# A change to a kernel

A Trainium2 kernel in raw Bass. Each change is traced through the code before it is run; then its result is given, and at the end why.

## The inputs

The reference program's inputs, by name, type and shape:

~~~text
x: float32 [128, 64, 128]
ctx_1024: float32 [128, 64, 128]
mask_BxS2_ff1: float32 [128, 64]
mask_BxS2_bk0: bool [128, 64]
g_xattn: float32 [4]
g_ffn: float32 [4]
L0_xattn_Wq: float32 [1024, 128]
L0_xattn_Wk: float32 [256, 128]
L0_xattn_Wv: float32 [256, 128]
L0_xattn_Wo: float32 [128, 1024]
L0_ffn_W_qkv: float32 [128, 384]
L0_ffn_b_qkv: float32 [384]
L0_ffn_W_gate: float32 [128, 8]
L0_ffn_b_gate: float32 [8]
L0_ffn_W_experts: float32 [8, 128, 128]
L0_ffn_b_experts: float32 [8, 128]
L1_xattn_Wq: float32 [128, 128]
L1_xattn_bq: float32 [128]
L1_xattn_Wk: float32 [128, 128]
L1_xattn_bk: float32 [128]
L1_xattn_Wv: float32 [128, 128]
L1_xattn_bv: float32 [128]
L1_xattn_Wo: float32 [128, 128]
L1_xattn_bo: float32 [128]
L1_ffn_sg: float32 [352, 128]
L1_ffn_su: float32 [352, 128]
L1_ffn_sd: float32 [128, 352]
L1_ffn_rg: float32 [7, 352, 128]
L1_ffn_ru: float32 [7, 352, 128]
L1_ffn_rd: float32 [7, 128, 352]
L1_ffn_wr: float32 [7, 128]
L1_ffn_rb: float32 [7]
L2_xattn_rms_scale: float32 [128]
L2_xattn_q_w: float32 [4, 128, 32]
L2_xattn_kv_w: float32 [2, 1, 128, 32]
L2_xattn_out_w: float32 [4, 32, 128]
L2_ffn_Wr: float32 [128, 8]
L2_ffn_br: float32 [8]
L2_ffn_W1: float32 [8, 128, 512]
L2_ffn_W2: float32 [8, 512, 128]
L3_xattn_Wq: float32 [128, 1024]
L3_xattn_Wk: float32 [128, 1024]
L3_xattn_Wv: float32 [128, 1024]
L3_xattn_Wo: float32 [1024, 128]
L3_ffn_W_r: float32 [128, 128]
L3_ffn_W_k: float32 [128, 128]
L3_ffn_W_v: float32 [128, 128]
L3_ffn_mu_r: float32 [128]
L3_ffn_mu_k: float32 [128]
~~~

## The kernel

This version passes the check below. Parts that the changes do not touch are left out, as marked.

~~~python
# ... lines 1 to 3 stand in the diff
ALU = mybir.AluOpType
ACT = mybir.ActivationFunctionType
F32 = mybir.dt.float32
F32R = mybir.dt.float32r
U8 = mybir.dt.uint8
U32 = mybir.dt.uint32
BF16 = mybir.dt.bfloat16
AX_X = mybir.AxisListType.X
P = 128
B, S, D = 128, 64, 128
NT = B * S // P
GT = 256
TPG = GT // P
BPG = GT // S
NG = B * S // GT
PAIRS = NG // 2
LN_EPS = 1e-5
RMS_EPS = 1e-6
F32_MIN = -3.4028234663852886e38
E_F32 = 2.718281828459045
MASK_FILL = -2.3819763e38
I_FF, E_FF1 = 352, 7
FFN2, E_FF2 = 512, 8
E_FF0 = 8
ROPE_D = 32
CREDIT = 64
SMALL = [
    ("gates", 8), ("ident", 128),
    ("l0x_wq", 1024), ("l0x_wk", 256), ("l0x_wv", 256), ("l0x_wo", 1024),
# ... lines 33 to 42 left out
SMALL_AT, _n = {}, 0
for _name, _w in SMALL:
    SMALL_AT[_name] = (_n, _n + _w)
    _n += _w
SMALL_W = _n
LATE_AT = SMALL_AT["l0x_wq"][0]
FIRST_W = SMALL_AT["l0x_wo"][1]
LATE = ["l3x_wq", "l3x_wk", "l3x_wv", "l3x_wo"]
for _i, _name in enumerate(LATE):
    SMALL_AT[_name] = (LATE_AT + 1024 * _i, LATE_AT + 1024 * (_i + 1))
assert LATE_AT + 1024 * len(LATE) <= SMALL_AT["l1x_wq"][0]
# ... lines 54 to 63 left out
class Layer:
    def __init__(self, n, name, order, uses, body_banks, heads=0, scale=1.0, cross=False,
# ... lines 66 to 68 left out
        self.heads, self.scale, self.cross = heads, scale, cross
# ... lines 70 to 76 left out
    def use(self, item):
        return (self.front if item in self.front else self.body).index(item)
# ... lines 79 to 114 left out
        self.layer, self.pair, self.par = layer, pair, par
# ... lines 116 to 125 left out
        self.sem, self.per, self.base, n = sem, per, {}, self.credit
        for layer in layers:
# ... lines 128 to 131 left out
        per = self.per[g.layer.name]
# ... lines 133 to 136 left out
        self.sems, self.per, self.base, n = sems, per, {}, self.credit
        for layer in layers:
# ... lines 139 to 143 left out
        per = self.per[g.layer.name]
# ... lines 145 to 150 left out
    def bank(self, g, u):
        return self.slots[(g.par * self.uses + u) % len(self.slots)]
# ... lines 153 to 156 left out
def build(nc, x_in, ctx_in, ctxT_in, mask1_in, mask2_in, small_in, late_in, w1_in, w2_in, out):
    layers = make_layers()
    L0X, L0F, L1X, L1F, L2X, L2F, L3X, L3F = layers
    base = {b: CREDIT for b in range(8)}
    bank_base = []
    for layer in layers:
        bank_base.append(dict(base))
        layer.front_ring = Ring((4, 5), len(layer.front), dict(base))
        layer.body_ring = Ring(layer.body_banks, len(layer.body), dict(base))
        rings = [layer.front_ring, layer.body_ring]
        if layer.heads:
# ... lines 168 to 173 left out
    ctx = ExitStack()
    with ctx:
        def sb(name, shape, dt=F32):
            return ctx.enter_context(nc.sbuf_tensor(name, shape, dt))
        def step(name, **per):
            return Step(ctx.enter_context(nc.semaphore(name)), layers, per)
        def dma_step(name, **per):
            return DmaStep([ctx.enter_context(nc.semaphore(f"{name}{i}")) for i in range(2)], layers, per)
        ps = ctx.enter_context(nc.psum_tensor("ps", [P, 8, 512], F32))
# ... lines 183 to 216 left out
        with ExitStack() as shared:
            def sb_shared(name, shape):
                return shared.enter_context(nc.sbuf_tensor(name, shape, F32))
            arena_b = sb_shared("arena_b", [P, 8192])
            arena_a = sb_shared("arena_a", [P, 8192])
            probs = sb_shared("probs", [P, 2, TPG, 16 * S])
            pT = sb_shared("pT", [P, TPG, 8, P])
            oT = sb_shared("oT", [P, TPG, 8, P])
# ... lines 225 to 253 left out
        def w(name):
            a, b = SMALL_AT[name]
            return small[:, a:b]
        filled = [ctx.enter_context(nc.semaphore(f"filled{b}")) for b in range(8)]
        drained = [ctx.enter_context(nc.semaphore(f"drained{b}")) for b in range(8)]
# ... lines 259 to 276 left out
        s_rexp = step("s_rexp", l0f=1, l1f=1)
        s_acc = step("s_acc", l0f=12)
        s_act = step("s_act", l1f=24)
        s_mix = step("s_mix", l3f=6)
        s_relu = step("s_relu", l3f=1)
        s_upd = step("s_upd", l0f=2, l1x=2, l1f=1, l3f=1)
        s_xlo = step("s_xlo", l1f=1)
        s_rank = step("s_rank", l0f=1, l1f=1)
        s_res = step("s_res", l3x=2)
        def sem(name):
            return ctx.enter_context(nc.semaphore(name))
        m_iota, m_const, m_self = sem("m_iota"), sem("m_const"), sem("m_self")
        m_veps, m_rstd, m_xn, m_xt, m_xtev = sem("m_veps"), sem("m_rstd"), sem("m_xn"), sem("m_xt"), sem("m_xtev")
        m_logit, m_gin, m_top, m_exp = sem("m_logit"), sem("m_gin"), sem("m_top"), sem("m_exp")
        m_back = sem("m_back")
        m_got = [sem(f"m_got{i}") for i in range(2)]
        m_pick, m_count, m_place, m_scat, m_table = sem("m_pick"), sem("m_count"), sem("m_place"), sem("m_scat"), sem("m_table")
        m_x = [sem(f"m_x{i}") for i in range(XG)]
        m_w = [sem(f"m_w{i}") for i in range(4)]
        m_y = [sem(f"m_y{i}") for i in range(2)]
        m_tx, m_xhi, m_xlo, m_up, m_act = sem("m_tx"), sem("m_xhi"), sem("m_xlo"), sem("m_up"), sem("m_act")
# ... lines 298 to 303 stand in the diff
        s_m1 = ctx.enter_context(nc.semaphore("s_m1"))
        s_m2 = ctx.enter_context(nc.semaphore("s_m2"))
        s_w1 = ctx.enter_context(nc.semaphore("s_w1"))
        s_hi = ctx.enter_context(nc.semaphore("s_hi"))
        s_lo = ctx.enter_context(nc.semaphore("s_lo"))
        s_late = ctx.enter_context(nc.semaphore("s_late"))
        s_w2 = ctx.enter_context(nc.semaphore("s_w2"))
        s_const = ctx.enter_context(nc.semaphore("s_const"))
        s_zero = ctx.enter_context(nc.semaphore("s_zero"))
        s_tanh = ctx.enter_context(nc.semaphore("s_tanh"))
        s_mask = ctx.enter_context(nc.semaphore("s_mask"))
        s_onemu = ctx.enter_context(nc.semaphore("s_onemu"))
        s_scale = ctx.enter_context(nc.semaphore("s_scale"))
        s_out = ctx.enter_context(nc.semaphore("s_out"))
        s_ready = ctx.enter_context(nc.semaphore("s_ready"))
# ... lines 319 to 324 stand in the diff
            nc2 = 2 if layer is L0X else 8
            arena = arena_a[:, par * 4096:par * 4096 + BPG * nc2 * S]
            return arena.rearrange("p (b c k) -> p b c k", b=BPG, k=S)
        def k_spread(par):
            return arena_a[:, par * 4096:(par + 1) * 4096].rearrange("p (h t) -> p h t", h=16)
        def k_rope(par):
            return arena_b[:, par * 1024:(par + 1) * 1024].rearrange("p (b n) -> p b n", b=BPG)
        def v_small(par):
            return vsmall[:, par, :].rearrange("p (b c e) -> p b c e", b=BPG, e=16)
        def v_rope(par):
            return vsmall[:, par, 0:BPG * 64].rearrange("p (b e) -> p b e", b=BPG)
        def w1_expert(e):
            return w("l1f_shared") if e == 0 else w1_sb[:, (e - 1) * EXPERT1:e * EXPERT1]
        UP1, UP2 = 2 * I_FF, FFN2
        def as_r(ap):
            return ap.bitcast(F32R)
        def up_full(layer, e):
            return w1_expert(e)[:, 0:UP1] if layer is L1F else w2_sb[:, e * EXPERT2:e * EXPERT2 + UP2]
        def up_hi(layer, e):
            if layer is L1F:
                return parts_a[:, e * UP1:(e + 1) * UP1]
# ... lines 346 to 352 left out
        w1_sb = arena_b
        w2_sb = arena_a
        xT_chunk = qT[:, :, 0:4, :].rearrange("p a c t -> p a (c t)")
        xn_all = arena_b[:, :].rearrange("p (n d) -> p n d", d=D)
        def up_pair(e):
            return parts_b[:, bass.ds(e, 2 * UP2)]
        def mask_staged():
            return arena_b[:, 0:NT * S].rearrange("p (n k) -> p n k", k=S)
        def silu_buf(k):
            return kT[:, k % 2, :]
        def bank(b, n=512):
            return ps[:, b, 0:n]
# ... lines 365 to 381 left out
                for i in range(-2, first):
                    iteration(Group(layer, 0, 0).ahead(i))
                if layer is unrolled:
                    for i in range(first, NG - last):
                        iteration(Group(layer, 0, 0).ahead(i))
                    continue
                count = (NG - 2 - first) // 2
                with eng.Fori(0, count) as pair:
                    at = Group(layer, pair, 0).ahead(first)
                    iteration(at, whole=True)
                    iteration(at.ahead(1), whole=True)
                for i in range(first + 2 * count, NG - last):
                    iteration(Group(layer, 0, 0).ahead(i))
        block = ctx.enter_context(nc.Block())
        @block.sync
        def _(sp):
            for s in filled + drained:
                sp.sem_inc(s, CREDIT)
            for s in steps:
                sp.sem_inc(s.sem, s.credit)
            for s in (s_ctx, s_kspread):
# ... lines 403 to 411 stand in the diff
            out_v = out.rearrange("b s d -> (b s) d").rearrange("(n p) d -> p n d", p=P)
            sp.wait_ge(s_const, 3)
            spare = scr[E_FF2 * REGION:ROWS, :].rearrange("(p r) d -> p r d", p=P)
            for i in range(SPARE):
                a, b = 8 * i, min(8 * i + 8, 2 * TILES2)
                sp.dma_start(spare[:, a:b, :],
                             vsmall[:, :, :].rearrange("p a n -> p (a n)")[:, 0:(b - a) * D]
                             .rearrange("p (r d) -> p r d", d=D)).then_inc(m_spare, 16)
            def load_mask(dst, src, sem, n0, n1):
                src_v = src.rearrange("(n b) k -> b n k", b=2)
                for b in range(2):
                    sp.dma_start(dst[b * S:(b + 1) * S, :, :],
                                 src_v[b, n0:n1, :].partition_broadcast(S)).then_inc(sem, 16)
            def start(layer):
                if layer is L0F:
                    sp.wait_ge(s_zero, 2)
                    for b in L0X.body_banks:
                        sp.wait_ge(drained[b], bank_base[1][b])
                    load_mask(mask_staged(), mask1_in, s_m1, 0, NT)
                if layer is L1F:
                    for b in L1X.body_banks:
# ... lines 433 to 458 left out
                row = sp.value_load(table[0:1, 0, i:i + 1], min_val=0, max_val=ROWS - GT)
                sp.dma_start(xg[:, i % XG, :, :],
                             scr[bass.ds(row, GT), :].rearrange("(t p) d -> p t d", p=P)).then_inc(m_x[i % XG], 16)
            def load_weights(i):
                if i >= 4:
                    sp.wait_ge(m_up, 2 * (i - 4) + 2)
                e = sp.value_load(table[0:1, 1, i:i + 1], min_val=0, max_val=EXPERT2 * (E_FF2 - 1))
                sp.dma_start(wbuf[:, i % 4, :], up_pair(e)).then_inc(m_w[i % 4], 16)
            def store_tile(i):
                sp.wait_ge(m_out, i + 1)
                sp.dma_start(scr_y[i * GT:(i + 1) * GT, :].rearrange("(t p) d -> p t d", p=P),
                             acc[:, i % 2, :, :]).then_inc(m_y[i % 2], 16)
            def experts():
                sp.wait_ge(m_total, 1)
                sp.wait_ge(m_zero, 1)
                for e in range(E_FF2):
                    end = sp.value_load(ends[0:1, e:e + 1], min_val=0, max_val=E_FF2 * REGION - GT)
                    sp.dma_start(scr[bass.ds(end, GT), :].rearrange("(t p) d -> p t d", p=P),
                                 acc[:, 0, :, :]).then_inc(m_pad, 16)
                sp.wait_ge(m_pad, 16 * E_FF2)
                sp.wait_ge(m_spare, 16 * SPARE)
# ... lines 480 to 485 stand in the diff
                load_weights(1)
                load_weights(2)
                for i in range(TILES2):
                    if i + 2 < TILES2:
                        load_tile(i + 2)
                    if i + 3 < TILES2:
                        load_weights(i + 3)
                    if i >= 2:
                        store_tile(i - 2)
                store_tile(TILES2 - 2)
                store_tile(TILES2 - 1)
            traverse(sp, do, start, experts)
            sp.wait_ge(s_out, 16 * NG)
        @block.gpsimd
        def _(pool):
            pool.memset(neghalf[:, :], -0.5).then_inc(s_const, 1)
            pool.memset(e_base[:, :], E_F32).then_inc(s_const, 1)
            pool.memset(vsmall[:, :, :], 0.0).then_inc(s_const, 1)
            pool.iota(iota_d, [[1, P]], base=0, channel_multiplier=-1,
                      allow_small_or_imprecise_dtypes=True).then_inc(m_iota, 1)
            pool.iota(ebase[:, :], [[REGION, 8]], base=0, channel_multiplier=0,
# ... lines 507 to 512 left out
            def start(layer):
                if layer is L0F:
                    for b in L0X.body_banks:
                        pool.wait_ge(drained[b], bank_base[1][b])
                    pool.memset(arena_a[:, 0:4096], 0.0).then_inc(s_zero, 1)
                if layer is L2X:
                    for b in L1F.body_banks:
                        pool.wait_ge(drained[b], bank_base[4][b])
                    pool.memset(arena_b[:, 0:2048], 0.0).then_inc(s_zero, 1)
# ... lines 522 to 563 left out
            def do(layer, item, g):
# ... lines 565 to 576 left out
                    pool.tensor_tensor(route[:, 1, 0:n], e_base[:, 0:n], route[:, 0, 0:n],
                                       ALU.pow).then_inc(s_rexp.sem, 1)
                if item[0] == "N":
                    t, nh = item[1], layer.heads
                    pool.wait_ge(s_rv.sem, s_rv.after(g, t))
                    pr = probs[:, g.par, t, 0:nh * S].rearrange("p (h k) -> p h k", k=S)
                    pool.tensor_tensor(pr, pr, rv[:, t, 0:nh].unsqueeze(2).to_broadcast([P, nh, S]),
                                       ALU.mult).then_inc(s_probs.sem, 1)
            traverse(pool, do, start, dispatch, unrolled=L3X)
        @block.tensor
        def _(pe):
            def take(ring, g, u):
                b = ring.bank(g, u)
                pe.wait_ge(drained[b], ring.count(g, u) - 1)
                return b
            def wait_drained(ring, g, u):
                pe.wait_ge(drained[ring.bank(g, u)], ring.count(g, u))
            def last_uses(layer, kinds):
                return [v for v, item in enumerate(layer.front) if item[0] in kinds][-2:]
            def mm(o, lhsT, rhs, start=True, stop=True):
                return nc.tensor.matmul(o, lhsT, rhs, start=start, stop=stop, skip_group_check=True)
# ... lines 598 to 603 stand in the diff
                if layer is L1F:
                    pe.wait_ge(s_w1, 16)
                if layer is L2F:
                    for b in range(8):
                        pe.wait_ge(drained[b], bank_base[5][b])
# ... lines 609 to 614 stand in the diff
                u = layer.use(item)
                kind, j = item[0:2]
                xT = xcT[:, g.par, 0:GT]
                cT = xcT[:, g.par, GT:2 * GT]
                if u == 1:
                    wait_drained(ring, g, 0)
                if kind == "E":
                    i = item[2]
                    b = take(ring, g, u)
                    mm(bank(b), xT[:, j * P:(j + 1) * P],
                       w("l0f_we")[:, i * 512:(i + 1) * 512]).then_inc(filled[b], 1)
                    return
                b = take(ring, g, u)
                o = bank(b)
                if kind == "F":
                    for t in range(TPG):
                        pe.wait_ge(s_xn.sem, s_xn.after(g, t))
                        last = nc.tensor.transpose(o[:, t * P:(t + 1) * P], xn[:, g.par, t, :], ident)
                    if layer is L2X:
                        for t in range(TPG):
                            pe.wait_ge(s_xn.sem, s_xn.after(g, 2 + t))
                            last = nc.tensor.transpose(o[:, GT + t * P:GT + (t + 1) * P], ctxn[:, g.par, t, :], ident)
                    last.then_inc(filled[b], 1)
# ... lines 638 to 640 left out
                if kind == "Q" and layer is not L2X:
                    for i in range(2):
                        c = 2 * j + i
                        last = mm(o[:, i * GT:(i + 1) * GT], w(layer.name + "_wq")[:, c * P:(c + 1) * P], xT)
                elif kind == "K" and layer is not L2X:
                    for i in range(2):
                        c = 2 * j + i
                        last = mm(o[:, i * GT:(i + 1) * GT], w(layer.name + "_wk")[:, c * P:(c + 1) * P], cT)
                elif kind == "Q" or kind == "K":
                    ww = w("l2x_wq") if kind == "Q" else w("l2x_wk")
                    for i in range(2):
                        last = mm(o[:, i * GT:(i + 1) * GT], ww[:, i * P:(i + 1) * P], xT if kind == "Q" else cT)
                elif kind == "QK":
                    mm(o[:, 0:GT], w(layer.name + "_wq"), xT)
                    last = mm(o[:, GT:2 * GT], w(layer.name + "_wk"), cT if layer.cross else xT)
                elif kind == "V":
                    src = cT if layer.cross else xT
                    wv = w(layer.name + "_wv")
                    seqs = [j] if layer is L3X else range(BPG)
                    n = {"l3x": 512, "l0x": 128, "l0f": 64, "l1x": 64, "l2x": 32}[layer.name]
                    for i, q in enumerate(seqs):
                        for half in range(2):
                            ww = wv if layer is L2X else wv[:, half * n:(half + 1) * n]
                            last = mm(o[half * S:(half + 1) * S, i * n:(i + 1) * n],
                                      src[:, q * S:(q + 1) * S], ww)
                elif kind == "G":
                    ne = layer.experts
                    for t in range(TPG):
                        last = mm(o[:, t * ne:(t + 1) * ne], xT[:, t * P:(t + 1) * P], w(layer.name + "_wg"))
                elif kind == "C":
                    pe.wait_ge(s_route.sem, s_route.after(g, 8))
                    for t in range(TPG):
                        last = nc.tensor.transpose(o[0:8, t * P:(t + 1) * P], comb[:, g.par, t, :], ident)
                elif kind == "Z":
                    wait_drained(ring, g, layer.use(("C", 0)))
                    last = mm(o[:, 0:D], combT[0:8, g.par, j * P:(j + 1) * P], w("l0f_be")[0:8, :])
                last.then_inc(filled[b], 1)
            def heads_times_values(layer, g, t, u, ut):
                ring = layer.body_ring
                for j in range(2):
# ... lines 681 to 703 stand in the diff
                if kind in ("L", "M", "H", "P", "N"):
                    return
                if item in layer.front:
                    front(layer, item, g)
                    return
                u = layer.use(item) if kind != "S" else None
                xT = xcT[:, g.par, 0:GT]
                if kind == "S":
                    t = item[1]
                    b = take(layer.score_ring, g, t)
                    o = score_bank(b)
                    if t == 0:
                        for v in last_uses(layer, ("Q", "K", "QK")):
                            wait_drained(fr, g, v)
                        if layer in (L0F, L1X):
                            pe.wait_ge(s_kspread.sem(g), s_kspread.all(g))
                    if layer in (L0F, L1X):
                        pe.sem_inc(s_ready, 1)
                        for half in range(2):
                            for hb in range(2):
                                rows = slice(half * S, (half + 1) * S)
                                last = mm(o[hb * S:(hb + 1) * S, half * 512:(half + 1) * 512],
                                          qT[rows, g.par, 0, t * P + hb * S:t * P + (hb + 1) * S],
                                          k_spread(g.par)[rows, 8 * half:8 * half + 8,
                                                          t * P + hb * S:t * P + (hb + 1) * S])
                    if layer is L2X:
                        for hb in range(2):
                            last = mm(o[hb * S:(hb + 1) * S, 0:4 * S],
                                      qT[:, g.par, 0, t * P + hb * S:t * P + (hb + 1) * S],
                                      k_rope(g.par)[:, 2 * t + hb, :])
                    if layer in (L0X, L3X):
                        pe.sem_inc(s_ready, 1)
                        for c in range(8):
                            for half in range(2):
                                rows = slice(half * S, (half + 1) * S)
                                for hb in range(2):
                                    last = mm(o[hb * S:(hb + 1) * S, half * 512 + c * S:half * 512 + (c + 1) * S],
                                              qT[rows, g.par, c, t * P + hb * S:t * P + (hb + 1) * S],
                                              k_heads(g.par)[rows, c // 4 if layer is L0X else c, 2 * t + hb, :])
                    last.then_inc(filled[b], 1)
                elif kind == "T":
                    t = item[1]
                    pe.wait_ge(s_probs.sem, s_probs.after(g, t))
                    nchunk = layer.heads * S // P
                    for j in range(layer.uses["T"]):
# ... lines 749 to 753 left out
                        last.then_inc(filled[b], 1)
                elif kind == "A":
# ... lines 756 to 760 left out
                    if layer in (L0X, L3X):
                        heads_times_values(layer, g, t, u, ut)
                        return
                    for j in range(layer.uses["A"]):
# ... lines 765 to 767 left out
                            if v == j or layer.uses["A"] == 1:
                                wait_drained(ring, g, ut + v)
                        if layer is L2X:
                            for c in range(2):
                                last = mm(o[:, c * P:(c + 1) * P], pT[:, t, c, :],
                                          v_rope(g.par)[:, 2 * t:2 * t + 2, :])
                        else:
                            for c in range(8):
                                last = mm(o[:, c * 32:(c + 1) * 32], pT[:, t, c, :],
                                          v_small(g.par)[:, 2 * t:2 * t + 2, c, :])
                        last.then_inc(filled[b], 1)
                elif kind == "X":
                    t = item[1]
                    wait_drained(ring, g, layer.use(("A", t)))
                    b = take(ring, g, u)
                    nc.tensor.transpose(bank(b)[:, 0:P], o_sb[:, t, :], ident).then_inc(filled[b], 1)
                elif kind == "W":
                    t = item[1]
                    chunks = 8 if layer in (L0X, L3X) else 1
                    if chunks == 8:
                        for v in range(layer.uses["A"]):
                            wait_drained(ring, g, layer.use(("A", t)) + v)
# ... lines 790 to 795 stand in the diff
                    last.then_inc(filled[b], 1)
                elif kind == "U":
                    e, c = item[1:]
                    if item == ("U", 0, 0):
                        pe.wait_ge(s_xlo.sem, s_xlo.after(g, 0))
                    if c == 0 and first_of(g):
                        pe.wait_ge(s_lo, e + 1)
                    b = take(ring, g, u)
                    r0, n = HID1[c] if layer is L1F else (2 * c * P, P)
                    for i in range(2):
                        a = r0 + i * (I_FF if layer is L1F else P)
                        hi, lo = (as_r(v(layer, e)[:, a:a + n]) for v in (up_hi, up_lo))
                        o = bank(b)[0:n, i * GT:(i + 1) * GT]
                        mm(o, hi, as_r(xhi[:, g.par, :]), stop=False)
                        mm(o, hi, as_r(xlo[:, g.par, :]), start=False, stop=False)
                        last = mm(o, lo, as_r(xhi[:, g.par, :]), start=False)
                    last.then_inc(filled[b], 1)
                elif kind == "D":
                    e = item[1]
                    nch = 3 if layer is L1F else 4
                    for c in range(nch if layer is L1F else 2):
                        wait_drained(ring, g, layer.use(("U", e, c)))
                    b = take(ring, g, u)
                    for t in range(TPG):
                        for c in range(nch):
# ... lines 821 to 828 left out
                            last = mm(bank(b)[:, t * D:(t + 1) * D],
                                      qT[0:n, e % 2, c, t * P:(t + 1) * P], rhs, start=c == 0, stop=c == nch - 1)
                    last.then_inc(filled[b], 1)
                elif kind == "KF":
                    pe.wait_ge(s_mix.sem, s_mix.after(g, 5))
                    b = take(ring, g, u)
                    mm(bank(b)[:, 0:GT], w("l3f_wk"), qT[:, g.par, 1, :]).then_inc(filled[b], 1)
                elif kind == "RF":
                    b = take(ring, g, u)
                    for t in range(TPG):
                        last = mm(bank(b)[:, t * D:(t + 1) * D], qT[:, g.par, 0, t * P:(t + 1) * P], w("l3f_wr"))
                    last.then_inc(filled[b], 1)
                elif kind == "VF":
                    pe.wait_ge(s_relu.sem, s_relu.after(g, 0))
                    b = take(ring, g, u)
                    for t in range(TPG):
                        last = mm(bank(b)[:, t * D:(t + 1) * D], qT[:, g.par, 3, t * P:(t + 1) * P], w("l3f_wv"))
                    last.then_inc(filled[b], 1)
            def logits(c):
# ... lines 848 to 857 left out
                for t in range(CHUNK):
                    last = mm(bank(6)[:, t * 8:(t + 1) * 8], xT_chunk[:, c % 2, t * P:(t + 1) * P], w("l2f_wg"))
                last.then_inc(m_logit, 1)
            def counts(c):
# ... lines 862 to 865 left out
                mm(bank(7, width), ltri[:, :], pick[:, c, :], stop=False)
                for t in range(CHUNK):
                    n = CHUNK - t
                    last = mm(bank(7)[:, (t + 1) * 8:width].rearrange("p (n e) -> p n e", e=8), ones[:, :],
# ... lines 870 to 872 left out
            def turn(i):
# ... lines 874 to 879 left out
            def up(i):
                pe.wait_ge(m_xlo, i + 1)
                pe.wait_ge(m_w[i % 4], 16 * (i // 4 + 1))
                for j in range(2):
                    if i >= 2:
                        pe.wait_ge(m_act, 2 * (i - 2) + j + 1)
                    for k in range(2):
# ... lines 887 to 889 left out
                        mm(o, hi, as_r(xhi[:, i % 2, :]), stop=False)
                        mm(o, hi, as_r(xlo[:, i % 2, :]), start=False, stop=False)
                        last = mm(o, lo, as_r(xhi[:, i % 2, :]), start=False)
                    last.then_inc(m_up, 1)
            def down(i, e):
# ... lines 895 to 897 left out
                for t in range(TPG):
                    for c in range(4):
                        last = mm(bank(4 + i % 2)[:, t * D:(t + 1) * D], qT[:, i % 2, c, t * P:(t + 1) * P],
                                  w2_sb[:, bass.ds(e + (FFN2 + c * D), D)], start=c == 0, stop=c == 3)
                last.then_inc(m_down, 1)
            def experts():
# ... lines 904 to 909 left out
                turn(0)
                for i in range(TILES2):
                    if i + 1 < TILES2:
                        turn(i + 1)
# ... lines 914 to 922 left out
        def _(act):
            def wait_filled(ring, g, u):
                b = ring.bank(g, u)
                act.wait_ge(filled[b], ring.count(g, u))
# ... lines 927 to 929 left out
            def start(layer):
                if layer is L0X:
# ... lines 932 to 934 left out
                if layer is L1X:
# ... lines 936 to 939 left out
                    nc.scalar.dma_start(small[:, LATE_AT:LATE_AT + 1024 * len(LATE)], late_in).then_inc(s_late, 16)
# ... lines 941 to 949 left out
                if layer in (L1F, L2F):
# ... lines 951 to 956 left out
                    for e in range(8):
                        nc.scalar.activation(as_r(up_hi(layer, e)), up_full(layer, e), ACT.Copy).then_inc(s_hi, 1)
            def do(layer, item, g):
# ... lines 960 to 964 left out
                if kind == "F":
# ... lines 966 to 969 left out
                    elif layer is L1F:
                        nc.scalar.activation(xcT[:, g.par, 0:GT], bank(b, GT), ACT.Copy)
                        nc.scalar.activation(as_r(xhi[:, g.par, :]), bank(b, GT), ACT.Copy).then_inc(drained[b], 1)
                    else:
                        nc.scalar.activation(xcT[:, g.par, 0:GT], bank(b, GT), ACT.Copy).then_inc(drained[b], 1)
                elif kind == "Q" and layer is not L2X:
                    b = wait_filled(fr, g, u)
                    j = item[1]
                    nc.scalar.activation(qT[:, g.par, 2 * j:2 * j + 2, :].rearrange("p c t -> p (c t)"), bank(b),
                                         ACT.Copy).then_inc(drained[b], 1)
# ... lines 980 to 986 left out
                elif kind == "V" and layer in (L0X, L3X):
# ... lines 988 to 990 left out
                    last = nc.scalar.activation(o, bank(b), ACT.Copy)
                    last.then_inc(drained[b], 1)
                elif kind == "V" and layer is L1X:
                    b = wait_filled(fr, g, u)
                    for half in range(2):
                        rows = slice(half * S, (half + 1) * S)
                        last = nc.scalar.activation(v_small(g.par)[rows, :, :, half * 8:(half + 1) * 8],
                                                    bank(b)[rows, 0:BPG * 64].rearrange("p (q c d) -> p q c d", c=8, d=8),
                                                    ACT.Copy)
                    last.then_inc(drained[b], 1)
                elif kind == "V" and layer is L2X:
                    b = wait_filled(fr, g, u)
                    for half in range(2):
                        rows = slice(half * S, (half + 1) * S)
                        last = nc.scalar.activation(v_rope(g.par)[rows, :, half * 32:(half + 1) * 32],
                                                    bank(b)[rows, 0:BPG * 32].rearrange("p (q d) -> p q d", d=32),
                                                    ACT.Copy)
                    last.then_inc(drained[b], 1)
                elif kind == "C":
                    b = wait_filled(fr, g, u)
                    nc.scalar.activation(combT[:, g.par, :], bank(b, GT)[0:8, :], ACT.Copy).then_inc(drained[b], 1)
                elif kind == "P" and layer is L0F:
# ... lines 1013 to 1016 left out
                    for h in range(layer.heads):
                        last = nc.scalar.activation(probs[:, g.par, t, h * S:(h + 1) * S],
                                                    score_bank(b)[:, h * S:(h + 1) * S], ACT.Exp,
                                                    bias=negmax[:, t, h:h + 1], scale=layer.scale,
                                                    accum_out=sm[:, t, h:h + 1])
                    last.then_inc(drained[b], 1)
                elif kind == "P":
                    t = item[1]
                    if layer in (L1X, L2X):
                        act.wait_ge(s_sub.sem, s_sub.after(g, t))
                    else:
                        wait_drained(layer.score_ring, g, t)
                    pr = probs[:, g.par, t, 0:layer.heads * S]
                    nc.scalar.activation(pr, pr, ACT.Exp, scale=layer.scale).then_inc(s_exp.sem, 1)
                elif kind == "T":
                    t = item[1]
                    for j in range(layer.uses["T"]):
                        b = wait_filled(ring, g, u + j)
                        n = min(4, layer.heads * S // P)
                        nc.scalar.activation(pT[:, t, 4 * j:4 * j + n, :].rearrange("p c t -> p (c t)"),
                                             bank(b, n * P), ACT.Copy).then_inc(drained[b], 1)
                elif kind == "A" and layer in (L0X, L3X):
# ... lines 1039 to 1051 stand in the diff
                    nc.scalar.activation(oT[:, t, 0, :], bank(b, P), ACT.Copy).then_inc(drained[b], 1)
                elif kind == "U" and layer is L1F:
                    e, c = item[1:]
                    n = HID1[c][1]
                    b = wait_filled(ring, g, u)
                    k = 3 * e + c
                    before = up_stages[k - 2]
                    gb = g if k >= 2 else g.back(1)
                    wait_drained(ring, gb, layer.use(before))
                    nc.scalar.activation(silu_buf(k)[0:n, :], bank(b)[0:n, 0:GT], ACT.Silu).then_inc(s_act.sem, 1)
                elif kind == "U":
                    e, c = item[1:]
                    b = wait_filled(ring, g, u)
                    nc.scalar.activation(qT[:, e % 2, 2 * c:2 * c + 2, :].rearrange("p c t -> p (c t)"), bank(b),
                                         ACT.Gelu).then_inc(drained[b], 1)
                elif kind == "RF":
                    b = wait_filled(ring, g, u)
                    act.wait_ge(s_upd.sem, s_upd.after(g.back(2), 0))
                    nc.scalar.activation(acc[:, g.par, :, :].rearrange("p t d -> p (t d)"), bank(b, GT),
                                         ACT.Sigmoid).then_inc(drained[b], 1)
            def turned(i):
# ... lines 1073 to 1075 left out
                nc.scalar.activation(as_r(xhi[:, i % 2, :]), bank(6 + i % 2, GT), ACT.Copy).then_inc(m_xhi, 1)
            def experts():
                for c in range(NCHUNK):
                    if c >= 2:
                        act.wait_ge(m_logit, c - 1)
                    for q in range(2):
                        act.wait_ge(m_xt, 2 * c + q + 1)
                        nc.scalar.activation(xT_chunk[:, c % 2, q * 512:(q + 1) * 512], bank(4 + q),
                                             ACT.Copy).then_inc(m_xtev, 1)
# ... lines 1085 to 1097 left out
        def _(dve):
            def wait_filled(ring, g, u):
                b = ring.bank(g, u)
                dve.wait_ge(filled[b], ring.count(g, u))
# ... lines 1102 to 1104 left out
            def start(layer):
                if layer is not L0X:
# ... lines 1107 to 1109 left out
                if layer is L0X:
# ... lines 1111 to 1138 left out
                if layer is L0X:
# ... lines 1140 to 1244 left out
            def softmax(layer, g, t):
                nh = layer.heads
# ... lines 1247 to 1276 left out
            def softmax_sum(layer, g, t):
                nh = layer.heads
# ... lines 1279 to 1287 left out
            def residual(layer, g, t, src, extra=None):
                return dve.scalar_tensor_tensor(out=xt(g, t), in0=src, scalar=tgate[:, layer.n:layer.n + 1],
                                                in1=xt(g, t), op0=ALU.mult, op1=ALU.add)
            def do(layer, item, g):
# ... lines 1292 to 1294 left out
                if kind == "L":
                    if layer is L0X and type(g.pair) is int and (g.pair, g.par) == (1, 0):
# ... lines 1297 to 1311 left out
                elif kind == "K" and layer is not L2X:
                    b = wait_filled(fr, g, u)
                    j = item[1]
                    last = dve.tensor_copy(arena_b[:, g.par * 4096 + j * 512:g.par * 4096 + (j + 1) * 512], bank(b))
# ... lines 1316 to 1337 left out
                elif kind == "V" and layer is L0F:
                    b = wait_filled(fr, g, u)
                    for half in range(2):
                        rows = slice(half * S, (half + 1) * S)
                        bv = w(layer.name + "_bv")[rows, :].rearrange("p (c d) -> p c d", d=8)
                        last = dve.tensor_tensor(v_small(g.par)[rows, :, :, half * 8:(half + 1) * 8],
                                                 bank(b)[rows, 0:BPG * 64].rearrange("p (q c d) -> p q c d", c=8, d=8),
# ... lines 1345 to 1350 left out
                elif kind == "A" and layer in (L0F, L1X, L2X):
# ... lines 1352 to 1355 left out
                    src = bank(b, c * 2 * e).rearrange("p (c b e) -> p c b e", b=2, e=e)
                    if layer is L0F:
                        wait_drained(fr, g, layer.use(("Z", t)))
                    for half in range(2):
                        rows = slice(half * S, (half + 1) * S)
                        o = o_sb[rows, t, :].rearrange("p (c e) -> p c e", e=e)
                        if layer is L0F:
                            moe = acc[rows, g.par, t, :].rearrange("p (c e) -> p c e", e=e)
                            last = dve.tensor_tensor(o, src[rows, :, half, :], moe, ALU.add)
                        elif layer is L1X:
                            bv = w("l1x_bv")[rows, :].rearrange("p (c e) -> p c e", e=e)
                            last = dve.tensor_tensor(o, src[rows, :, half, :], bv, ALU.add)
                        else:
                            last = dve.tensor_copy(o, src[rows, :, half, :])
# ... lines 1370 to 1373 left out
                elif kind == "E":
# ... lines 1375 to 1379 left out
                    for i in range(4):
                        e = 4 * j + i
                        src, cw = bank(b)[:, i * D:(i + 1) * D], comb[:, g.par, t, e:e + 1]
                        if e == 0:
                            add = dve.tensor_scalar(a, src, cw, None, ALU.mult)
                        else:
                            add = dve.scalar_tensor_tensor(out=a, in0=src, scalar=cw, in1=a,
# ... lines 1387 to 1415 left out
                elif kind == "D":
# ... lines 1417 to 1420 left out
                    else:
                        r = e - 1 if layer is L1F else e
                        for t in range(TPG):
                            src = bank(b)[:, t * D:(t + 1) * D]
                            if e == 0:
                                last = dve.tensor_scalar(acc[:, g.par, t, :], src, comb[:, g.par, t, r:r + 1], None, ALU.mult)
                            else:
                                last = dve.scalar_tensor_tensor(out=acc[:, g.par, t, :], in0=src,
# ... lines 1429 to 1598 left out
def _pack_small(np, a):
    def rows(v, n=P):
# ... lines 1601 to 1606 left out
    def value_bias(v):
        v = v.reshape(8, 2, 8)
        return np.concatenate([rows(v[:, 0].reshape(-1), S), rows(v[:, 1].reshape(-1), S)], 0)
# ... lines 1610 to 1621 left out
    p["l0x_wo"] = a["L0_xattn_Wo"].reshape(D, 2, 2, 4, 64).transpose(2, 4, 1, 3, 0).reshape(P, 1024)
# ... lines 1623 to 1625 left out
    p["l0f_wg"], p["l0f_bg"] = a["L0_ffn_W_gate"], rows(a["L0_ffn_b_gate"])
# ... lines 1627 to 1631 left out
    p["l1x_bq"], p["l1x_bk"], p["l1x_bv"] = col(a["L1_xattn_bq"]), col(a["L1_xattn_bk"]), rows(a["L1_xattn_bv"])
    p["l1x_wo"], p["l1x_bo"] = a["L1_xattn_Wo"].T, rows(a["L1_xattn_bo"])
    p["l1f_wg"], p["l1f_bg"] = a["L1_ffn_wr"].T, rows(a["L1_ffn_rb"])
# ... lines 1635 to 1642 left out
    p["l2f_wg"], p["l2f_bg"] = a["L2_ffn_Wr"], rows(a["L2_ffn_br"])
    p["l3x_wq"], p["l3x_wk"], p["l3x_wv"] = a["L3_xattn_Wq"], a["L3_xattn_Wk"], value_cols(a["L3_xattn_Wv"])
    p["l3x_wo"] = a["L3_xattn_Wo"].reshape(8, P, D).transpose(1, 0, 2).reshape(P, 1024)
    p["l3f_wr"], p["l3f_wk"], p["l3f_wv"] = a["L3_ffn_W_r"].T, a["L3_ffn_W_k"].T, a["L3_ffn_W_v"].T
    p["l3f_mur"], p["l3f_muk"] = col(a["L3_ffn_mu_r"]), col(a["L3_ffn_mu_k"])
    p["gates"] = rows(np.stack([a["g_xattn"], a["g_ffn"]], 1).reshape(-1))
    p["ident"] = np.eye(P, dtype=np.float32)
    p["earlier"] = rows((np.arange(8)[:, None] > np.arange(8)[None, :]).astype(np.float32).reshape(-1))
    half = ROPE_D // 2
    d = np.arange(P) % ROPE_D
    timescale = np.float32(10000.0) ** (np.float32(2.0 / ROPE_D) * (d % half).astype(np.float32))
    sign = np.where(d < half, -1.0, 1.0).astype(np.float32)[:, None]
# ... lines 1655 to 1664 left out
    return (np.concatenate([p[name] for name, _ in SMALL], 1), np.concatenate([p[name] for name in LATE], 1), np.concatenate(w1, 1), np.concatenate(w2, 1))
def kernel(**inputs):
    import numpy as _np
    import concourse.bacc as _bacc
    from concourse import mybir as _mybir
    from concourse.bass_utils import run_bass_kernel_spmd as _run
# ... lines 1671 to 1673 left out
    named = {
        "x": a["x"], "ctx": a["ctx_1024"], "ctxT": ctxT, "mask1": a["mask_BxS2_ff1"], "mask2": a["mask_BxS2_bk0"],
# ... lines 1676 to 1688 left out
~~~

## The check

Each version is built for the chip and then run in the instruction-level simulator with its race detector on. The run must end, and the outputs must be finite and agree with the reference within bounds. A version can fail by a data race, a semaphore race, a deadlock, NaN or inf, wrong values, a read of memory that it has not written, or a refusal by the build. The simulator fills memory that was never written with NaN and refuses most reads of bytes that still belong to an earlier tile. The race detector takes semaphore waits and drains, with what follows from them, as order. Queue order serves between TensorE's matmuls and transposes, except in the row-tile case below; on another engine it does not order a compute instruction's write after an earlier compute instruction's read, whatever the distance. It also counts as data races, when nothing orders them, two engines on one PSUM bank and 32-partition quadrant, reads included; two matmuls from different row tiles of one tiling mode into one bank and quadrant; and two Pool instructions in which different Q7 cores both read or both write the same 16 partitions, the cores being counted from each operand's start partition. A wait on an engine's compute instruction covers its earlier compute instructions. Most reads of SBUF or PSUM bytes last written under another tensor's name are refused, padding included.

## Change 1, to the kernel above

~~~diff
--- before.py
+++ after.py
@@ -1,3 +1,4 @@
+import itertools
 from contextlib import ExitStack
 import concourse.bass as bass
 from concourse import mybir
@@ -298,6 +299,7 @@
         m_down, m_out = sem("m_down"), sem("m_out")
         m_spare, m_zero, m_total, m_pad = sem("m_spare"), sem("m_zero"), sem("m_total"), sem("m_pad")
         s_small = ctx.enter_context(nc.semaphore("s_small"))
+        s_swap = ctx.enter_context(nc.semaphore("s_swap"))
         s_rest = ctx.enter_context(nc.semaphore("s_rest"))
         s_x0 = ctx.enter_context(nc.semaphore("s_x0"))
         s_x = ctx.enter_context(nc.semaphore("s_x"))
@@ -319,6 +321,7 @@
         steps = [s_stats, s_aggr, s_veps, s_rstd, s_xn, s_rope, s_mx, s_masked, s_sub,
                  s_exp, s_sum, s_rv, s_probs, s_route, s_rexp, s_acc, s_act, s_mix, s_relu, s_upd, s_rank, s_xlo, s_res]
         ident = w("ident")
+        wo_swapped = arena_b[:, 6144:7168]
         def k_heads(par):
             return arena_b[:, par * 4096:par * 4096 + 2048].rearrange("p (c b k) -> p c b k", b=BPG, k=S)
         def v_heads(layer, par):
@@ -403,9 +406,14 @@
                 for i in range(2):
                     sp.sem_inc(s.sems[i], s.credit)
             x_v = x_in.rearrange("b s d -> (b s) d").rearrange("(n p) d -> p n d", p=P)
+            def swap_wo(src, a, b):
+                for half in range(2):
+                    sp.dma_start(wo_swapped[half * S:(half + 1) * S, :],
+                                 src[(1 - half) * S:(2 - half) * S, a:b]).then_inc(s_swap, 16)
             n = TPG * 2
             sp.dma_start(x_sb[:, 0:n, :], x_v[:, 0:n, :]).then_inc(s_x0, 16)
             sp.dma_start(small[:, 0:FIRST_W], small_in[:, 0:FIRST_W]).then_inc(s_small, 16)
+            swap_wo(small_in, *SMALL_AT["l0x_wo"])
             sp.dma_start(x_sb[:, n:NT, :], x_v[:, n:NT, :]).then_inc(s_x, 16)
             sp.dma_start(small[:, FIRST_W:SMALL_W], small_in[:, FIRST_W:SMALL_W]).then_inc(s_rest, 16)
             ctx_v = ctx_in.rearrange("b s d -> (b s) d").rearrange("(n p) d -> p n d", p=P)
@@ -480,6 +488,8 @@
                 sp.wait_ge(m_table, 1)
                 sp.wait_ge(m_scat, 16 * NT)
                 sp.wait_ge(s_lo, 16)
+                a = LATE.index("l3x_wo") * 1024
+                swap_wo(late_in, a, a + 1024)
                 load_tile(0)
                 load_weights(0)
                 load_tile(1)
@@ -598,6 +608,7 @@
             def start(layer):
                 if layer is L0X:
                     pe.wait_ge(s_small, 16)
+                    pe.wait_ge(s_swap, 32)
                     pe.wait_ge(s_const, 3)
                 if layer is L0F:
                     pe.wait_ge(s_rest, 16)
@@ -609,6 +620,7 @@
                     pe.wait_ge(s_w2, 16)
                 if layer is L3X:
                     pe.wait_ge(s_late, 16)
+                    pe.wait_ge(s_swap, 64)
                     pe.wait_ge(m_out, TILES2)
             def front(layer, item, g):
                 ring = layer.front_ring
@@ -681,23 +693,16 @@
                     wait_drained(ring, g, ut + j)
                 banks = [take(ring, g, u + j) for j in range(2)]
                 pe.sem_inc(s_ready, 1)
-                blocks = [(0, hb) for hb in range(2)] if layer is L0X else [(i, hb) for i in range(4) for hb in range(2)]
-                for turn in ((0, 1), (1, 0)):
-                    halves = (0, 1) if turn == (0, 1) else (1, 0)
-                    for i, hb in blocks:
-                        for half in halves:
-                            j = turn[half]
-                            rows = slice(half * S, (half + 1) * S)
-                            if layer is L0X:
-                                last = mm(bank(banks[j])[rows, hb * 256:(hb + 1) * 256],
-                                          v_heads(layer, g.par)[rows, 2 * t + hb, j, :],
-                                          pT[rows, t, 4 * j:4 * j + 4, hb * S:(hb + 1) * S])
-                            else:
-                                last = mm(bank(banks[j])[rows, i * P + hb * S:i * P + (hb + 1) * S],
-                                          v_heads(layer, g.par)[rows, 2 * t + hb, 4 * j + i, :],
-                                          pT[rows, t, 4 * j + i, hb * S:(hb + 1) * S])
-                            if turn == (1, 0) and (i, hb) == blocks[-1]:
-                                last.then_inc(filled[banks[j]], 1)
+                n = 2 if layer is L0X else 8
+                for c, half, hb in itertools.product(range(n), range(2), range(2)):
+                    rows = slice(half * S, (half + 1) * S)
+                    to = slice((half ^ hb) * S, ((half ^ hb) + 1) * S)
+                    w0, heads = 512 // n, 8 // n
+                    last = mm(bank(banks[half])[to, c * w0:(c + 1) * w0],
+                              v_heads(layer, g.par)[rows, 2 * t + hb, c, :],
+                              pT[rows, t, c * heads:(c + 1) * heads, hb * S:(hb + 1) * S])
+                    if (c, hb) == (n - 1, 1):
+                        last.then_inc(filled[banks[half]], 1)
             def do(layer, item, g):
                 ring, fr = layer.body_ring, layer.front_ring
                 kind = item[0]
@@ -790,6 +795,15 @@
                     else:
                         wait_drained(ring, g, layer.use(("X", t)))
                     b = take(ring, g, u)
+                    if chunks == 8:
+                        for c in range(8):
+                            for hb in range(2):
+                                toks = slice(hb * S, (hb + 1) * S)
+                                wo = w(layer.name + "_wo") if hb == 0 else wo_swapped
+                                last = mm(bank(b)[toks, 0:D], oT[:, t, c, toks], wo[:, c * D:(c + 1) * D],
+                                          start=c == 0, stop=c == 7)
+                        last.then_inc(filled[b], 1)
+                        return
                     for c in range(chunks):
                         last = mm(bank(b)[:, 0:D], oT[:, t, c, :], w(layer.name + "_wo")[:, c * D:(c + 1) * D],
                                   start=c == 0, stop=c == chunks - 1)
@@ -1039,13 +1053,11 @@
                     t = item[1]
                     for j in range(2):
                         b = wait_filled(ring, g, u + j)
-                        if layer is L0X:
-                            o = oT[:, t, 4 * j:4 * j + 4, :].rearrange("p i (b q) -> p b i q", b=2)
-                            i = bank(b).rearrange("p (b i q) -> p b i q", b=2, i=4)
-                        else:
-                            o = oT[:, t, 4 * j:4 * j + 4, :].rearrange("p c t -> p (c t)")
-                            i = bank(b)
-                        nc.scalar.activation(o, i, ACT.Copy).then_inc(drained[b], 1)
+                        for hb in range(2):
+                            rows = slice((j ^ hb) * S, ((j ^ hb) + 1) * S)
+                            last = nc.scalar.activation(oT[rows, t, :, hb * S:(hb + 1) * S],
+                                                        bank(b)[rows, :].rearrange("p (c q) -> p c q", q=S), ACT.Copy)
+                        last.then_inc(drained[b], 1)
                 elif kind == "X":
                     t = item[1]
                     b = wait_filled(ring, g, u)
~~~

### Trace

1. Hunks in order.
- `import itertools`.
- New semaphore `s_swap`.
- `wo_swapped = arena_b[:, 6144:7168]`, a view of the arena.
- SP: `swap_wo`, two DMAs into partition halves, first called from `small_in` after the `small` load.
- SP `experts`: a second `swap_wo` from `late_in`.
- PE: waits `s_swap` 32 (L0X) and 64 (L3X).
- `heads_times_values`: new loop, operands, output banks and partitions.
- PE "W": two 64-token halves, the second using `wo_swapped`.
- ACT "A": two activations per bank into `oT`.

2. Source bytes of the swap. `wo_swapped[half*S:(half+1)*S, :]` takes `src[(1-half)*S:(2-half)*S, a:b]`: half 0 gets rows 64:128, half 1 gets rows 0:64. The first call uses the 1024 columns of "l0x_wo" in `small_in`. The second uses `LATE.index("l3x_wo") * 1024` = 3072, so 3072:4096 of the four-block `late_in`, which ACT loads whole as 4096 columns. Shapes are [64, 1024] on both sides. Each call increments by 16 twice.

3. Semaphore counts. Can the wait for 32 be met by wrong increments? The second call is issued after `sp.wait_ge(m_table, 1)`, in the L2F experts phase. PE's own work for that table follows its L0X wait in program order, so the last two increments come after the first wait is over. 64 is the full total. Both waits demand every increment issued so far; no partial count is used.

4. Residents of `arena_b` 6144:7168 in L0X. `k_heads(0)` spans 0:2048 and `k_heads(1)` 4096:6144. DVE K writes are `par*4096 + j*512`; L3X has j up to 3, ending at 2048 or 6144. `v_heads` and `k_spread` lie in `arena_a`. `mask_staged` is 0:4096, since NT*S = 64*64. `k_rope` and the Pool memset stop at 2048. None of these touches 6144. The region ends exactly where the second K buffer leaves off.

5. Later tenants. `w1_sb` covers 7 * EXPERT1 from column 0 and may reach 6144, but its load for L1F waits for `s_mask` 1, which DVE raises at the start of L1X, long after PE's last L0X "W". `xn_all` covers all 8192 columns in L2F; tiles 48 to 55 lie on the region. Can the second swap overwrite a tile still being read? SP first waits `m_table` 1 and `m_scat` 16*NT. `m_scat` counts all 64 scatters at 16, so their source reads have ended; the table rests on the counts, which rest on all logits and thus on the PE transposes. `w2_sb` is `arena_a`, so `down` does not need the region. Lines 225 to 253, which may place other tensors over the shared arenas, are left out; nothing printed puts `wbuf` or `xg` there.

6. `heads_times_values`, L0X: n = 2, w0 = 256, heads = 4. First trip c=0, half=0, hb=0: bank `banks[0]`, partitions 0:64, columns 0:256; stationary `v_heads[0:64, 2t, 0, :]` [64,64]; moving `pT[0:64, t, 0:4, 0:64]`, 256 columns. Next, hb=1: partitions 64:128 of the same bank. Then half=1, hb=0: bank `banks[1]`, partitions 64:128; hb=1: partitions 0:64. Last, c=1, half=1, hb=1: `banks[1]`, 0:64, columns 256:512. The old pairing was value index j with pT chunks 4j:4j+4; the new c gives the same pairing.

7. L3X: n = 8, w0 = 64, heads = 1. Middle trip c=4, half=1, hb=1: rows 64:128, output partitions 0:64 of `banks[1]`, columns 256:320, pT chunk 4. The old index 4j+i is c. The moving operand is [64,1,64], 64 columns against 64 of output; the old L0X already matched a three-dim moving operand with a flat output.

8. Do two row tiles meet in one bank and quadrant? Row tile is `half` and bank is `banks[half]`, so each bank sees one row tile only. Its two column tiles, `half ^ hb`, lie in disjoint quadrants. `take` waits for the bank's previous drain. The Trainium skill allows different column tiles in one bank and forbids only row tiles sharing it. No collision exists here.

9. Completion. `(c, hb) == (n - 1, 1)` fires once per half: for half 0 after its last matmul, for half 1 after its last. At the first increment every matmul into `banks[0]` precedes it in the same row tile, while the two remaining matmuls write `banks[1]`. One increment per bank, as the ring expects.

10. ACT "A". For j=0: hb=0 reads rows 0:64 into `oT[0:64, t, :, 0:64]`; hb=1 reads rows 64:128 into `oT[64:128, t, :, 64:128]`. For j=1: rows 64:128 with tokens 0:64, then rows 0:64 with tokens 64:128. The four blocks tile all of `oT[:, t]`. Input [64, 8, 64] matches output [64, 8, 64], and partitions agree. L0X column c*256 + i*64 + q is chunk 4c+i, position q. Only the second activation increments `drained`, which covers the first. Overwriting an earlier group's `oT` is held by `wait_filled`, since PE's earlier "W" reads precede the new fill on PE.

11. PE "W". It waits for both "A" drains before reading. For hb=0, partition half equals the original half and `l0x_wo` fits. For hb=1, partition half p holds dimensions of half 1-p, and `wo_swapped` holds wo rows 1-p at p. The contraction agrees chunk by chunk: oT chunk c with wo columns c*128. The other layers keep the old loop.

12. Two accumulations open at once in one bank: does hb=1's start at c=0 erase hb=0's bits? hb=0 writes partitions 0:64, quadrants 0 and 1; hb=1 writes 64:128, quadrants 2 and 3. The Trainium skill states that `first_mm` clears the bank only on quadrants the output touches. Bits of the other half survive. Both stop at c=7, and the increment sits on the last matmul, issued after every hb=0 matmul under a full 128-row contraction, so row tiles do not differ. The `return` skips the later increment, so `filled` rises once.

13. Forecast. Index algebra, bank use and counts all close. The riskiest new access is the second write into `wo_swapped` over `xn_all`; `sp.wait_ge(m_scat, 16 * NT)` with the `m_table` wait closes it on the printed lines. The hidden aliasing of lines 225 to 253 is the remaining uncertainty. A pass is expected.

Verdict before the run: it passes the check (chance of passing: 83 in 100).

### Result

The version passed the check. It also gave the right result on a Trainium2 chip.

## Why change 1 passed

A near version failed with a data race:

~~~text
PsumBankConflict: PSUM bank conflict (core 0): PE WRITE(ps) and the earlier PE WRITE(ps) both use PSUM bank 6, partitions 64-95, and nothing orders them: the earlier instruction is PE instruction #188 and engine PE is only synchronized with PE instructions through #152. PSUM collision: two Tensor Engine matmuls from different row tiles (stationary operands at SBUF partitions 0 and 64, tiling mode 64x64) write the same PSUM bank quadrant (partitions 64-127 and 64-127) without ordering. The PE array runs different row tiles of one tiling mode concurrently; on trn2 this is NRT error 1004 (PSUM_COLLISION) at 4 or more fp32 columns per matmul and silently wrong sums at 1-2 columns.
[cut]
~~~

From that version to this one:

~~~diff
--- before.py
+++ after.py
@@ -694,20 +694,14 @@
                 banks = [take(ring, g, u + j) for j in range(2)]
                 pe.sem_inc(s_ready, 1)
-                n = 1 if layer is L0X else 4
-                for halves in ((0, 1), (1, 0)):
-                    for i, half, hb in itertools.product(range(n), halves, range(2)):
-                        j = half if halves == (0, 1) else 1 - half
-                        rows = slice(half * S, (half + 1) * S)
-                        to = slice((half ^ hb) * S, ((half ^ hb) + 1) * S)
-                        if layer is L0X:
-                            last = mm(bank(banks[j])[to, hb * 256:(hb + 1) * 256],
-                                      v_heads(layer, g.par)[rows, 2 * t + hb, j, :],
-                                      pT[rows, t, 4 * j:4 * j + 4, hb * S:(hb + 1) * S])
-                        else:
-                            last = mm(bank(banks[j])[to, i * P + hb * S:i * P + (hb + 1) * S],
-                                      v_heads(layer, g.par)[rows, 2 * t + hb, 4 * j + i, :],
-                                      pT[rows, t, 4 * j + i, hb * S:(hb + 1) * S])
-                        if halves == (1, 0) and (i, hb) == (n - 1, 1):
-                            last.then_inc(filled[banks[j]], 1)
+                n = 2 if layer is L0X else 8
+                for c, half, hb in itertools.product(range(n), range(2), range(2)):
+                    rows = slice(half * S, (half + 1) * S)
+                    to = slice((half ^ hb) * S, ((half ^ hb) + 1) * S)
+                    w0, heads = 512 // n, 8 // n
+                    last = mm(bank(banks[half])[to, c * w0:(c + 1) * w0],
+                              v_heads(layer, g.par)[rows, 2 * t + hb, c, :],
+                              pT[rows, t, c * heads:(c + 1) * heads, hb * S:(hb + 1) * S])
+                    if (c, hb) == (n - 1, 1):
+                        last.then_inc(filled[banks[half]], 1)
             def do(layer, item, g):
                 ring, fr = layer.body_ring, layer.front_ring
@@ -1060,11 +1054,9 @@
                     for j in range(2):
                         b = wait_filled(ring, g, u + j)
-                        if layer is L0X:
-                            o = oT[:, t, 4 * j:4 * j + 4, :].rearrange("p i (b q) -> p b i q", b=2)
-                            i = bank(b).rearrange("p (b i q) -> p b i q", b=2, i=4)
-                        else:
-                            o = oT[:, t, 4 * j:4 * j + 4, :].rearrange("p c t -> p (c t)")
-                            i = bank(b)
-                        nc.scalar.activation(o, i, ACT.Copy).then_inc(drained[b], 1)
+                        for hb in range(2):
+                            rows = slice((j ^ hb) * S, ((j ^ hb) + 1) * S)
+                            last = nc.scalar.activation(oT[rows, t, :, hb * S:(hb + 1) * S],
+                                                        bank(b)[rows, :].rearrange("p (c q) -> p c q", q=S), ACT.Copy)
+                        last.then_inc(drained[b], 1)
                 elif kind == "X":
                     t = item[1]
~~~

The change could most easily have broken at the PSUM writes of `heads_times_values`, where two row tiles (stationary operand at partitions 0 and 64) run together. The line that keeps it right is `mm(bank(banks[half])[to, ...`: the bank is chosen by `half`, the same value that sets `rows`, so each bank receives one row tile only. Its two column tiles, `half ^ hb`, write partitions 0:64 and 64:128. The PSUM skill page states the rule: different column tiles may share a bank, different row tiles may not at the same time.

The near version chose `j = half if halves == (0, 1) else 1 - half`. In its second pass row tile 1 writes `banks[0]` and row tile 0 writes `banks[1]`, the banks that the other row tile wrote in the first pass, with no wait between. In L0X, (half 0, hb 1) writes `banks[0]` at 64:128 in pass one; (half 1, hb 0) writes the same bank and partitions in pass two. The message reports this kind of pair: operands at partitions 0 and 64, bank 6, partitions 64-127. The message does not name which pair of the loop it was.

Since a bank now holds one half of all eight chunks, the ACT copies scatter `(j ^ hb)` rows into `oT` to match.

The trace in hindsight. Step 8 decided it: "Row tile is `half` and bank is `banks[half]`, so each bank sees one row tile only."

Step 4 is false in "The region ends exactly where the second K buffer leaves off": the region 6144:7168 begins there, since the second K buffer ends at 6144; the conclusion that the two do not overlap stands. Step 9 holds: within the last c the order is half 0 hb 0, half 0 hb 1, half 1 hb 0, half 1 hb 1, so two matmuls remain after the first increment and both write `banks[1]`.

Step 5 leans on left-out lines (225 to 253, the L1F weight load and the scatters); the pass settles, for the simulator, its doubt about other tenants of columns 6144:7168, and the chip run gave right values. Step 10's claim that PE's earlier "W" reads precede the new fill is borne out by the clean run.

To carry over. When matmuls with stationary operands at different partition halves are rearranged, list for each PSUM bank and quadrant which row tiles write it: one row tile per bank needs no wait between the row tiles, and swapping banks between row tiles of one tiling mode in a later pass, with no wait or explicit drain between the passes, is unsafe unless each row tile keeps to its own quadrants, as the loop before the change did with `[rows, ...]` on both sides.
